# Second- and third-order feature interactions over gathered embeddings with a dense head

A Trainium2 kernel in raw Bass, and a series of changes to it. Each change is traced through the code, then its result is given.

SP loads weights, and Pool gathers 39 embedding rows per sample for four blocks of 128 samples; hand-placed semaphores order the engines. PE, ACT and DVE first fold the interaction weights into `weights`; then, per block, PE transposes the rows, ACT copies them into `xt` and `xd`, and DVE forms pairwise products in `products`. For each of four chunks PE multiplies products by features into the four `ring` PSUM banks, ACT copies these into the two `moments` buffers, and PE weighs them into `z2_bank`, while SP copies selected moments into `second` for the z1 matmuls. Seeding matmuls raise `moments_out` by 8, `moments_ready` by 4, and `moments_freed` and `z_kept` by 2, so that the first waits on free buffers are met. After the last block the dense layers run on PE and ACT, and SP stores the answer.

## The inputs

The reference program's inputs, by name, type and shape:

~~~text
dense_ctx: float32 [512, 16]
ids: int32 [512, 39]
tbl_0: float32 [1250, 64]
tbl_1: float32 [1000, 64]
tbl_2: float32 [1000, 64]
tbl_3: float32 [1000, 64]
tbl_4: float32 [1250, 64]
tbl_5: float32 [12500, 64]
tbl_6: float32 [1250, 64]
tbl_7: float32 [12500, 64]
tbl_8: float32 [12500, 64]
tbl_9: float32 [125000, 64]
tbl_10: float32 [12500, 64]
tbl_11: float32 [1000, 64]
tbl_12: float32 [12500, 64]
tbl_13: float32 [1250, 64]
tbl_14: float32 [12500, 64]
tbl_15: float32 [1000, 64]
tbl_16: float32 [125000, 64]
tbl_17: float32 [1000, 64]
tbl_18: float32 [125000, 64]
tbl_19: float32 [1250, 64]
tbl_20: float32 [1000, 64]
tbl_21: float32 [1000, 64]
tbl_22: float32 [1000, 64]
tbl_23: float32 [1000, 64]
tbl_24: float32 [1000, 64]
tbl_25: float32 [1250, 64]
tbl_26: float32 [1000, 64]
tbl_27: float32 [1000, 64]
tbl_28: float32 [1250, 64]
tbl_29: float32 [1000, 64]
tbl_30: float32 [12500, 64]
tbl_31: float32 [1250, 64]
tbl_32: float32 [1000, 64]
tbl_33: float32 [12500, 64]
tbl_34: float32 [1000, 64]
tbl_35: float32 [1000, 64]
tbl_36: float32 [1000, 64]
tbl_37: float32 [1000, 64]
tbl_38: float32 [1000, 64]
W_top1: float32 [272, 512]
b_top1: float32 [512]
W_top2: float32 [512, 256]
b_top2: float32 [256]
W_top3: float32 [256, 1]
L0_rec_W0: float32 [39, 39, 128]
L0_rec_W1: float32 [39, 128, 128]
~~~

## The kernel

This version passes the check below.

~~~python
FEATURES = 39
DIM = 64
HID = 128
BATCH = 512
BLOCK = 128
BLOCKS = BATCH // BLOCK
HALF = BLOCK // 2
SUB = HALF // 2
WINDOW = 32
GROUP = 8
PAIRS = 400
TOP1 = 512
TOP2 = 256
HALVES = (
    {"X": (0, 7), "M": (7, 6), "Y": (13, 7)},
    {"X": (20, 7), "M": (27, 5), "Y": (32, 7)},
)
FIRST = (0, 20)
COUNT = (20, 19)
SEGMENTS = ("MM", "XX", "XY", "YY", "MX", "MY")
def tri(n, i):
    return i * n - i * (i - 1) // 2
def layout_of_half(half):
    at, start = 0, {}
    for name in SEGMENTS:
        start[name] = at
        n, m = (HALVES[half][g][1] for g in name)
        at += n * (n + 1) // 2 if name[0] == name[1] else n * m
    return start, at
START = [layout_of_half(half)[0] for half in (0, 1)]
ROWS = [layout_of_half(half)[1] for half in (0, 1)]
PAIR_BASE = (0, ROWS[0])
CHUNKS = (
    dict(half=0, lo=0, hi=START[0]["MX"], window=20, own=(0, 0)),
    dict(half=0, lo=START[0]["YY"], hi=ROWS[0], window=7, own=(27, 12)),
    dict(half=1, lo=0, hi=START[1]["MX"], window=0, own=(20, 7)),
    dict(half=1, lo=START[1]["YY"], hi=ROWS[1], window=27, own=(0, 27)),
)
PAIR_ROWS = [c["hi"] - c["lo"] for c in CHUNKS]
CHUNK_ROWS = [c["hi"] - c["lo"] + c["own"][1] for c in CHUNKS]
WRAPPED = 59
MOMENT_TILES = tuple(
    [(3, PAIR_ROWS[3] + 4 * t, 4, 0, 32) for t in range(6)]
    + [(3, PAIR_ROWS[3] + 24, 3, 0, 32)]
    + [(1, PAIR_ROWS[1] + 6 * t, 6, 20, 12) for t in range(2)]
    + [(2, PAIR_ROWS[2], 7, 20, 7)]
)
TILES = len(MOMENT_TILES)
def slot_of(chunk, feature):
    slot = (feature - CHUNKS[chunk]["window"]) % FEATURES
    return slot if slot < WINDOW else None
def group_of(feature):
    half = int(feature >= FIRST[1])
    for name, (first, count) in HALVES[half].items():
        if first <= feature < first + count:
            return half, name, feature - first
def pair_features(half):
    out = []
    for name in SEGMENTS:
        (f, n), (g, m) = (HALVES[half][x] for x in name)
        if name[0] == name[1]:
            out += [(f + i, f + j) for i in range(n) for j in range(i, n)]
        else:
            out += [(f + i, g + j) for i in range(n) for j in range(m)]
    return out
def pieces_of_chunk(chunk):
    c = CHUNKS[chunk]
    out = []
    for name in SEGMENTS:
        row = START[c["half"]][name] - c["lo"]
        if not 0 <= row < PAIR_ROWS[chunk]:
            continue
        (f, n), (g, m) = (HALVES[c["half"]][x] for x in name)
        if name[0] == name[1]:
            out += [(row + tri(n, i), f + i, 1, f + i, n - i) for i in range(n)]
        else:
            out.append((row, f, n, g, m))
    return out
def rows_with(half, name, other):
    group, place = name
    n = HALVES[half][other][1]
    if group == other:
        base = START[half][group * 2]
        out = [(base + tri(n, place), 1, place, n - place)]
        out += [(base + tri(n, j) + place - j, 1, j, 1) for j in range(place)]
    elif group + other in START[half]:
        out = [(START[half][group + other] + place * n, 1, 0, n)]
    else:
        step = HALVES[half][group][1]
        out = [(START[half][other + group] + place, step, 0, n)]
    found = []
    for row, step, first, count in out:
        chunk = 2 * half + int(row >= START[half]["MX"])
        found.append((chunk, row - CHUNKS[chunk]["lo"], step, first, count))
    return found
CROSS = COUNT[0] * COUNT[1]
def extra_of(i):
    half, group, _ = group_of(i)
    if group == "Y":
        return 0, START[half]["YY"]
    if group == "X":
        return START[half]["MX"], ROWS[half] - START[half]["MX"]
    return None
def additions_of(i):
    half, group, place = group_of(i)
    other = 1 - half
    out = []
    for g, (first, _) in HALVES[half].items():
        for chunk, row, step, at, count in rows_with(half, (group, place), g):
            a = first + at - FIRST[half]
            if half == 0:
                source, steps = a * COUNT[1], (COUNT[1], 1)
            else:
                source, steps = a, (1, COUNT[1])
            out.append((source, [(steps[0], count), (steps[1], COUNT[other])],
                        chunk, slot_of(chunk, FIRST[other]), row, [(0, step), (1, 0)]))
    x, m, y = (HALVES[half][g] for g in "XMY")
    start = START[half]
    one, two = 2 * half, 2 * half + 1
    if group == "Y":
        for j in range(m[1]):
            out.append((CROSS + start["MM"] + tri(m[1], j), [(1, m[1] - j)],
                        two, slot_of(two, m[0] + j), start["MY"] - CHUNKS[two]["lo"] + j * y[1] + place, [(1, 0)]))
        for j in range(x[1]):
            out.append((CROSS + start["XX"] + tri(x[1], j), [(1, x[1] - j)],
                        one, slot_of(one, x[0] + j), start["XY"] + j * y[1] + place, [(1, 0)]))
        for chunk, row, step, at, count in rows_with(half, ("Y", place), "Y"):
            out.append((CROSS + start["XY"] + at, [(y[1], x[1]), (1, count)],
                        chunk, slot_of(chunk, x[0]), row, [(1, 0), (0, step)]))
    if group == "X":
        extra = CROSS - start["MX"]
        for chunk, row, step, at, count in rows_with(half, ("X", place), "X"):
            out.append((extra + start["MX"] + at, [(x[1], m[1]), (1, count)],
                        chunk, slot_of(chunk, m[0]), row, [(1, 0), (0, step)]))
        out.append((extra + start["MY"], [(y[1], m[1]), (1, y[1])],
                    one, slot_of(one, m[0]), start["XY"] + place * y[1], [(1, 0), (0, 1)]))
    return out
def build(nc, args):
    import concourse.bass as bass
    from concourse import mybir
    from contextlib import ExitStack
    FP = mybir.dt.float32
    ALU = mybir.AluOpType
    ACT = mybir.ActivationFunctionType
    ctx = ExitStack()
    with ctx:
        def sb(name, shape, dt=FP):
            return ctx.enter_context(nc.sbuf_tensor(name, shape, dt))
        def sem(name):
            return ctx.enter_context(nc.semaphore(name))
        SLOTS = len(CHUNKS) * WINDOW
        shared = sb("shared", [128, SLOTS * 128])
        weights_h = shared[:, :].rearrange("h (s r) -> h s r", r=128)
        products = [shared[:, n * 4096:(n + 1) * 4096].rearrange("p (b r) -> p b r", r=128) for n in range(2)]
        moments = [shared[:, (2 + n) * 4096:(3 + n) * 4096].rearrange("r (c q) -> r c q", c=WINDOW) for n in range(2)]
        weights = sb("weights", [128, SLOTS, 128])
        pair_w = [weights[:, 8 * n:8 * n + 7, :] for n in range(2)]
        pair_sum = weights[:, 16:23, :]
        w1 = sb("w1", [128, FEATURES * 128])
        z1_w = w1[:, 0:TILES * 128].rearrange("p (t h) -> p t h", h=128)
        z1_w2 = w1[:, TILES * 128:2 * TILES * 128].rearrange("p (t h) -> p t h", h=128)
        second = w1[:, 2 * TILES * 128:3 * TILES * 128].rearrange("p (t s) -> p t s", s=128)
        z = w1[:, 3 * TILES * 128:3 * TILES * 128 + 2 * BATCH]
        rows_in = sb("rows_in", [128, (FEATURES + 2) * DIM])
        xt_all = sb("xt", [128, 2 * FEATURES * HALF])
        xt = [xt_all[:, n * FEATURES * HALF:(n + 1) * FEATURES * HALF].rearrange("p (f b) -> p f b", b=HALF) for n in (0, 1)]
        pair_t = xt_all[:, FEATURES * HALF:FEATURES * HALF + PAIRS + CROSS]
        xd = sb("xd", [128, HALF, 2, WRAPPED])
        ids_now = sb("ids_now", [128, FEATURES], mybir.dt.int32)
        gate = sb("gate", [128, 2])
        ident = sb("ident", [128, 128])
        top1_w = rows_in[:, 0:2 * TOP1].rearrange("p (t n) -> p t n", n=TOP1)
        top1_wd = rows_in[0:16, 2 * TOP1:2 * TOP1 + TOP1]
        top2_w = rows_in[:, 3 * TOP1:3 * TOP1 + 4 * TOP2].rearrange("p (t n) -> p t n", n=TOP2)
        hidden1 = xt_all[:, 0:4 * BATCH].rearrange("p (t s) -> p t s", s=BATCH)
        xd_flat = xd[:, :, :, :].rearrange("p b q f -> p (b q f)")
        hidden2 = xd_flat[:, 0:2 * BATCH].rearrange("p (t s) -> p t s", s=BATCH)
        dense = xd_flat[0:16, 2 * BATCH:3 * BATCH]
        answer = xd_flat[0:1, 3 * BATCH:4 * BATCH]
        columns = xd_flat[:, 4 * BATCH:4 * BATCH + 8]
        bank = [ctx.enter_context(nc.psum_tensor(f"bank{n}", [128, 512], FP)) for n in range(8)]
        ring, flip, z2_bank, z1_bank = bank[0:4], bank[4:6], bank[6], bank[7]
        w0_loaded = sem("w0_loaded")
        w1_loaded = sem("w1_loaded")
        ids_loaded = sem("ids_loaded")
        z1w_loaded = sem("z1w_loaded")
        top_loaded = sem("top_loaded")
        second_loaded = [sem(f"second_loaded{c}") for c in range(4)]
        answer_stored = sem("answer_stored")
        ident_set = sem("ident_set")
        gate_passed = sem("gate_passed")
        edges_zeroed = sem("edges_zeroed")
        xd_zeroed = sem("xd_zeroed")
        places_zeroed = sem("places_zeroed")
        gathered = sem("gathered")
        pairs_summed = sem("pairs_summed")
        pairs_flipped = sem("pairs_flipped")
        pairs_ready = sem("pairs_ready")
        direct_a = sem("direct_a")
        direct_b = sem("direct_b")
        placed_a = sem("placed_a")
        placed_b = sem("placed_b")
        extra_done = sem("extra_done")
        added = sem("added")
        turned = sem("turned")
        kept_act = sem("kept_act")
        kept_dve = sem("kept_dve")
        flipped = sem("flipped")
        flip_freed = sem("flip_freed")
        xd_ready = sem("xd_ready")
        products_ready = sem("products_ready")
        moments_out = sem("moments_out")
        moments_ready = sem("moments_ready")
        moments_freed = sem("moments_freed")
        z1w_ready = sem("z1w_ready")
        z1_done = sem("z1_done")
        z_kept = sem("z_kept")
        top_done = sem("top_done")
        top_kept = sem("top_kept")
        CHUNK_TILES = [sum(t[0] == chunk for t in MOMENT_TILES) for chunk in range(4)]
        C_BANKS = SLOTS // 4
        FLIP_BANKS = 10
        GROUPS = HALF // GROUP
        SUB_GROUPS = GROUPS // 2
        BLOCK_GROUPS = len(CHUNKS) * GROUPS
        RING = len(ring)
        FREE_GROUPS = 2 * SUB_GROUPS
        def place_direct(op, tail, i, half, done):
            source = bank[4 * half + i % 4]
            moves = []
            one, two = 2 * half, 2 * half + 1
            if slot_of(one, i) is not None:
                moves.append((one, 0, START[half]["MX"]))
            if slot_of(two, i) is not None:
                own_y = group_of(i)[:2] == (half, "Y")
                moves.append((two, START[half]["YY" if own_y else "MX"], ROWS[half]))
            for n, (chunk, lo, hi) in enumerate(moves):
                row = lo - CHUNKS[chunk]["lo"]
                ins = op(weights_h[:, WINDOW * chunk + slot_of(chunk, i), row:row + hi - lo],
                         source[:, lo:hi], *tail)
                if n == len(moves) - 1:
                    ins.then_inc(done, 1)
        def ap_of(base, offset, axes):
            return bass.AP(base.tensor, base.offset + offset, [list(base.ap[0])] + [list(a) for a in axes])
        block = ctx.enter_context(nc.Block())
        @block.sync
        def _(sp):
            sp.dma_start(pair_w[0], args["pairs_a"].rearrange("(t p) h -> p t h", p=128)).then_inc(w0_loaded, 16)
            sp.dma_start(pair_w[1], args["pairs_b"].rearrange("(t p) h -> p t h", p=128)).then_inc(w0_loaded, 16)
            sp.dma_start(w1[:, :], args["w1"]).then_inc(w1_loaded, 16)
            sp.wait_ge(extra_done, FEATURES)
            sp.dma_start(z1_w, args["z1_a"].rearrange("t p h -> p t h")).then_inc(z1w_loaded, 16)
            sp.dma_start(z1_w2, args["z1_b"].rearrange("t p h -> p t h")).then_inc(z1w_loaded, 16)
            with sp.Fori(0, BLOCKS) as k:
                sp.wait_ge(z_kept, 2 * (k + 1))
                for chunk in (1, 2, 3):
                    sp.wait_ge(moments_ready, RING + BLOCK_GROUPS * k + GROUPS * (chunk + 1))
                    for t, (of, row, n, slot, slots) in enumerate(MOMENT_TILES):
                        if of == chunk:
                            src = moments[chunk % 2][row:row + n, slot:slot + slots, :]
                            sp.dma_start(second[0:n * slots, t, :], src).then_inc(second_loaded[chunk], 16)
            sp.wait_ge(flipped, 1 + FLIP_BANKS * BLOCKS)
            sp.dma_start(top1_w, args["W_top1"][0:256, :].rearrange("(t p) n -> p t n", p=128)).then_inc(top_loaded, 16)
            sp.dma_start(top1_wd, args["W_top1"][256:272, :]).then_inc(top_loaded, 16)
            sp.dma_start(top2_w, args["W_top2"].rearrange("(t p) n -> p t n", p=128)).then_inc(top_loaded, 16)
            sp.wait_ge(moments_out, FREE_GROUPS + BLOCK_GROUPS * BLOCKS)
            sp.dma_start(dense, args["dense_t"]).then_inc(top_loaded, 16)
            sp.dma_start(columns, args["columns"]).then_inc(top_loaded, 16)
            sp.wait_ge(top_kept, 7)
            sp.dma_start(args["out"].rearrange("s o -> o s"), answer).then_inc(answer_stored, 16)
            sp.wait_ge(answer_stored, 16)
        @block.gpsimd
        def _(pool):
            pool.memset(rows_in[:, 0:DIM], 0.0).then_inc(edges_zeroed, 1)
            pool.memset(rows_in[:, (FEATURES + 1) * DIM:], 0.0).then_inc(flipped, 1)
            pool.memset(gate[:, :], 0.0).then_inc(gate_passed, 1)
            pool.memset(ident[:, :], 1.0).then_inc(ident_set, 1)
            pool.wait_ge(ident_set, 1)
            pool.affine_select(out=ident[:, :], in_=ident[:, :], compare_op=ALU.is_equal, fill=0.0,
                               base=0, pattern=[[-1, 128]], channel_multiplier=1).then_inc(ident_set, 1)
            with pool.Fori(0, BLOCKS) as k:
                pool.wait_ge(gate_passed, k + 1)
                pool.wait_ge(flipped, 1 + FLIP_BANKS * k)
                pool.dma_start(ids_now[:, :], args["ids"][bass.ts(k, BLOCK), :]).then_inc(ids_loaded, 16)
                pool.wait_ge(ids_loaded, 16 * (k + 1))
                pool.tensor_tensor(gate[:, 1:2], gate[:, 0:1], gate[:, 0:1], ALU.add).then_inc(gate_passed, 1)
                for f in range(FEATURES):
                    pool.indirect_dma_start(
                        rows_in[:, (f + 1) * DIM:(f + 2) * DIM], None, args[f"tbl_{f}"],
                        bass.IndirectOffsetOnAxis(ap=ids_now[:, f:f + 1], axis=0)).then_inc(gathered, 16)
        @block.scalar
        def _(act):
            for n, width in enumerate((512, PAIRS + CROSS - 512)):
                act.wait_ge(pairs_flipped, n + 1)
                act.activation(pair_t[:, 512 * n:512 * n + width], ring[n][:, 0:width], ACT.Copy).then_inc(pairs_ready, 1)
            act.wait_ge(places_zeroed, 1)
            for i in range(FEATURES):
                act.wait_ge(direct_a, i + 1)
                place_direct(act.activation, (ACT.Copy,), i, 0, placed_a)
            def flip_out(k):
                at = FEATURES * HALF * (k % 2)
                for j in range(FLIP_BANKS):
                    act.wait_ge(flipped, 1 + FLIP_BANKS * k + j + 1)
                    tiles = flip[j % 2][:, :].rearrange("p (t s) -> p t s", s=BLOCK)
                    low, high = int(j == 0), 3 if j == FLIP_BANKS - 1 else 4
                    for part, lo, hi, f, of in ((0, low, 4, 4 * j - 1 + low, 0), (64, 0, high, 4 * j, HALF)):
                        out = xt_all[part:part + 64, bass.ds(at + HALF * f, HALF * (hi - lo))]
                        last = act.activation(out.rearrange("p (t s) -> p t s", s=HALF),
                                              tiles[part:part + 64, lo:hi, of:of + HALF], ACT.Copy)
                    last.then_inc(flip_freed, 1)
            def spread(k):
                at = FEATURES * HALF * (k % 2)
                act.wait_ge(flip_freed, FLIP_BANKS * (k + 1))
                for f, to, n in ((20, 20, 19), (0, 39, 13), (0, 0, 20), (13, 52, 7)):
                    for q in range(2):
                        part = slice(64 * q, 64 * q + 64)
                        rows = xt_all[part, bass.ds(at + HALF * f, HALF * n)].rearrange("p (f b) -> p b f", b=HALF)
                        last = act.activation(xd[part, :, q, to:to + n], rows, ACT.Copy)
                    last.then_inc(xd_ready, 1)
            flip_out(0)
            act.wait_ge(xd_zeroed, 1)
            spread(0)
            for v in range(0, C_BANKS, 2):
                act.wait_ge(turned, v + 1)
                act.activation(weights[:, 4 * v:4 * v + 4, :].rearrange("r s h -> r (s h)"),
                               ring[v % 4][:, :], ACT.Copy).then_inc(kept_act, 1)
            def chunk_out(k, chunk):
                act.wait_ge(moments_freed, 4 * k + chunk + 1)
                if chunk == 3:
                    act.wait_ge(second_loaded[1], 16 * CHUNK_TILES[1] * (k + 1))
                n = CHUNK_ROWS[chunk]
                out = moments[chunk % 2].rearrange("r c (q b) -> r c q b", q=2)
                for g in range(GROUPS):
                    act.wait_ge(moments_out, FREE_GROUPS + BLOCK_GROUPS * k + GROUPS * chunk + g + 1)
                    act.activation(out[0:n, :, :, GROUP * g:GROUP * (g + 1)],
                                   ring[g % 4][0:n, :].rearrange("r (b q c) -> r c q b", b=GROUP, q=2),
                                   ACT.Copy).then_inc(moments_ready, 1)
            def block_out(k, last):
                chunk_out(k, 1)
                chunk_out(k, 2)
                if not last:
                    act.wait_ge(products_ready, 8 * k + 1)
                    flip_out(k + 1)
                chunk_out(k, 3)
                if not last:
                    act.wait_ge(moments_out, FREE_GROUPS + BLOCK_GROUPS * (k + 1))
                    spread(k + 1)
                    act.wait_ge(second_loaded[2], 16 * CHUNK_TILES[2] * (k + 1))
                    chunk_out(k + 1, 0)
                act.wait_ge(moments_freed, 2 + 4 * (k + 1))
                act.activation(z[:, bass.ds(BATCH + BLOCK * k, BLOCK)], z2_bank[:, 0:BLOCK], ACT.Copy).then_inc(z_kept, 1)
                act.wait_ge(z1_done, k + 1)
                act.activation(z[:, bass.ds(BLOCK * k, BLOCK)], z1_bank[:, 0:BLOCK], ACT.Copy).then_inc(z_kept, 1)
            chunk_out(0, 0)
            with act.Fori(0, BLOCKS - 1) as k:
                block_out(k, False)
            block_out(BLOCKS - 1, True)
            act.wait_ge(top_loaded, 80)
            for t in range(4):
                act.wait_ge(top_done, t + 1)
                act.activation(hidden1[:, t, :], ring[t][:, :], ACT.Relu, bias=columns[:, t:t + 1]).then_inc(top_kept, 1)
            for t in range(2):
                act.wait_ge(top_done, t + 5)
                act.activation(hidden2[:, t, :], flip[t][:, :], ACT.Relu, bias=columns[:, 4 + t:5 + t]).then_inc(top_kept, 1)
            act.wait_ge(top_done, 7)
            act.activation(answer, z1_bank[0:1, :], ACT.Copy).then_inc(top_kept, 1)
        @block.vector
        def _(dve):
            for chunk in range(4):
                nc.vector.memset(weights_h[:, WINDOW * chunk:WINDOW * (chunk + 1), PAIR_ROWS[chunk]:], 0.0)
            for half in (0, 1):
                two = 2 * half + 1
                first = slot_of(two, HALVES[half]["Y"][0])
                yy = START[half]["MX"] - START[half]["YY"]
                for lo, hi in ((0, first), (first + 7, WINDOW)):
                    if hi > lo:
                        last = nc.vector.memset(weights_h[:, WINDOW * two + lo:WINDOW * two + hi, 0:yy], 0.0)
            last.then_inc(places_zeroed, 1)
            dve.wait_ge(w0_loaded, 32)
            nc.vector.tensor_tensor(pair_sum, pair_w[0], pair_w[1], ALU.add).then_inc(pairs_summed, 1)
            nc.vector.memset(xd[:, :, :, :].rearrange("p b q f -> p (b q f)"), 0.0).then_inc(xd_zeroed, 1)
            for i in range(FEATURES):
                dve.wait_ge(direct_b, i + 1)
                place_direct(nc.vector.tensor_copy, (), i, 1, placed_b)
            dve.wait_ge(placed_a, FEATURES)
            for i in range(FEATURES):
                dve.wait_ge(extra_done, i + 1)
                if i:
                    dve.wait_ge(added, i)
                else:
                    dve.wait_ge(placed_b, FEATURES)
                moves = additions_of(i)
                for n, (col, axes, chunk, slot, row, steps) in enumerate(moves):
                    source = ap_of(ring[i % 4][:, :], col, axes)
                    place = ap_of(shared[:, :], (WINDOW * chunk + slot) * 128 + row,
                                  [(128 * s + r, count) for (s, r), (_, count) in zip(steps, axes)])
                    ins = nc.vector.tensor_tensor(place, source, place, ALU.add)
                ins.then_inc(added, 1)
            for v in range(1, C_BANKS, 2):
                dve.wait_ge(turned, v + 1)
                nc.vector.tensor_copy(weights[:, 4 * v:4 * v + 4, :].rearrange("r s h -> r (s h)"),
                                      ring[v % 4][:, :]).then_inc(kept_dve, 1)
            dve.wait_ge(z1w_loaded, 32)
            nc.vector.tensor_tensor(z1_w, z1_w, z1_w2, ALU.add).then_inc(z1w_ready, 1)
            def multiply(k, x):
                dve.wait_ge(flip_freed, FLIP_BANKS * (k + 1))
                for chunk in range(4):
                    for s in range(2):
                        dve.wait_ge(moments_out, SUB_GROUPS * (8 * k + 2 * chunk + s + 1))
                        b = slice(SUB * s, SUB * (s + 1))
                        own, count = CHUNKS[chunk]["own"]
                        if count:
                            row = PAIR_ROWS[chunk]
                            nc.vector.tensor_copy(products[s][:, :, row:row + count],
                                                  x[:, own:own + count, b].rearrange("p f b -> p b f"))
                        for row, fa, na, fb, nb in pieces_of_chunk(chunk):
                            out = products[s][:, :, row:row + na * nb].rearrange("p b (i j) -> p b i j", i=na)
                            one, two = x[:, fa:fa + na, b], x[:, fb:fb + nb, b]
                            one = one.rearrange("p (f o) b -> p b f o", o=1).to_broadcast([128, SUB, na, nb])
                            two = two.rearrange("p (o f) b -> p b o f", o=1).to_broadcast([128, SUB, na, nb])
                            last = nc.vector.tensor_tensor(out, one, two, ALU.mult)
                        last.then_inc(products_ready, 1)
            with dve.Fori(0, BLOCKS // 2) as two_blocks:
                multiply(2 * two_blocks, xt[0])
                multiply(2 * two_blocks + 1, xt[1])
        @block.tensor
        def _(pe):
            pe.wait_ge(ident_set, 2)
            pe.wait_ge(pairs_summed, 1)
            for t in range(7):
                n = min(128, PAIRS + CROSS - 128 * t)
                last = nc.tensor.transpose(ring[t // 4][:, 128 * (t % 4):128 * (t % 4) + n],
                                           pair_sum[0:n, t, :], ident[0:n, 0:n])
                if t in (3, 6):
                    last.then_inc(pairs_flipped, 1)
            pe.wait_ge(pairs_ready, 2)
            pe.wait_ge(w1_loaded, 16)
            for i in range(FEATURES):
                for half, placed, done in ((0, placed_a, direct_a), (1, placed_b, direct_b)):
                    if i >= 4:
                        pe.wait_ge(placed, i - 3)
                    col = PAIR_BASE[half]
                    nc.tensor.matmul(bank[4 * half + i % 4][:, 0:ROWS[half]], w1[:, 128 * i:128 * (i + 1)],
                                     pair_t[:, col:col + ROWS[half]], start=True, stop=True).then_inc(done, 1)
            def flip_bank(k, j):
                if j == 0:
                    pe.wait_ge(gathered, 16 * FEATURES * (k + 1))
                for t in range(4 * j, 4 * j + 4):
                    last = nc.tensor.transpose(flip[j % 2][:, BLOCK * (t % 4):BLOCK * (t % 4 + 1)],
                                               rows_in[:, DIM * t:DIM * (t + 2)], ident[:, :])
                return last
            pe.wait_ge(placed_a, FEATURES)
            pe.wait_ge(placed_b, FEATURES)
            for i in range(FEATURES):
                if i >= 4:
                    pe.wait_ge(added, i - 3)
                extra = extra_of(i)
                w = w1[:, 128 * i:128 * (i + 1)]
                last = nc.tensor.matmul(ring[i % 4][:, 0:CROSS], w, pair_t[:, PAIRS:], start=True, stop=True)
                if extra:
                    col = PAIR_BASE[group_of(i)[0]] + extra[0]
                    last = nc.tensor.matmul(ring[i % 4][:, CROSS:CROSS + extra[1]], w, pair_t[:, col:col + extra[1]],
                                            start=True, stop=True)
                last.then_inc(extra_done, 1)
                if i == FEATURES // 2:
                    pe.wait_ge(edges_zeroed, 1)
                    for j in range(FLIP_BANKS):
                        if j >= 2:
                            pe.wait_ge(flip_freed, j - 1)
                        flip_bank(0, j).then_inc(flipped, 1)
            pe.wait_ge(added, FEATURES)
            for v in range(C_BANKS):
                if v >= 4:
                    pe.wait_ge(kept_dve if v % 2 else kept_act, v // 2 - 1)
                for s in range(4 * v, 4 * v + 4):
                    last = nc.tensor.transpose(ring[v % 4][:, 128 * (s % 4):128 * (s % 4 + 1)], weights_h[:, s, :], ident[:, :])
                last.then_inc(turned, 1)
            pe.wait_ge(kept_act, C_BANKS // 2)
            pe.wait_ge(kept_dve, C_BANKS // 2)
            nc.tensor.matmul(z1_bank[0:1, 0:1], ident[:, 0:1], ident[:, 0:1], start=True, stop=True).then_inc(moments_out, FREE_GROUPS)
            nc.tensor.matmul(z1_bank[0:1, 0:1], ident[:, 0:1], ident[:, 0:1], start=True, stop=True).then_inc(moments_freed, 2)
            nc.tensor.matmul(z1_bank[0:1, 0:1], ident[:, 0:1], ident[:, 0:1], start=True, stop=True).then_inc(moments_ready, RING)
            nc.tensor.matmul(z1_bank[0:1, 0:1], ident[:, 0:1], ident[:, 0:1], start=True, stop=True).then_inc(z_kept, 2)
            pe.wait_ge(z1w_ready, 1)
            def take_moments(k, chunk):
                n, window = CHUNK_ROWS[chunk], CHUNKS[chunk]["window"]
                for g in range(GROUPS):
                    s, q = divmod(g, SUB_GROUPS)
                    if q == 0:
                        pe.wait_ge(products_ready, 8 * k + 2 * chunk + s + 1)
                    pe.wait_ge(moments_ready, BLOCK_GROUPS * k + GROUPS * chunk + g + 1)
                    for j in range(GROUP):
                        out = ring[g % 4][0:n, 64 * j:64 * (j + 1)].rearrange("r (q c) -> r q c", q=2)
                        last = nc.tensor.matmul(out, products[s][:, GROUP * q + j, 0:n],
                                                xd[:, GROUP * g + j, :, window:window + WINDOW], start=True, stop=True)
                    last.then_inc(moments_out, 1)
            def weigh(k, chunk, flips):
                n = CHUNK_ROWS[chunk]
                pe.wait_ge(moments_ready, RING + BLOCK_GROUPS * k + GROUPS * (chunk + 1))
                if chunk == 0:
                    pe.wait_ge(z_kept, 2 * (k + 1))
                for c in range(WINDOW):
                    last = nc.tensor.matmul(z2_bank[:, 0:BLOCK], weights[0:n, WINDOW * chunk + c, :],
                                            moments[chunk % 2][0:n, c, :],
                                            start=(chunk == 0 and c == 0), stop=(chunk == 3 and c == WINDOW - 1))
                    if flips and c % 3 == 1 and c // 3 < FLIP_BANKS:
                        j = c // 3
                        pe.wait_ge(flip_freed, FLIP_BANKS * (k + 1) + j - 1)
                        flip_bank(k + 1, j).then_inc(flipped, 1)
                last.then_inc(moments_freed, 1)
            def whole_block(k, last_one):
                pe.wait_ge(xd_ready, 4 * (k + 1))
                take_moments(k, 1)
                weigh(k, 0, False)
                take_moments(k, 2)
                weigh(k, 1, not last_one)
                take_moments(k, 3)
                weigh(k, 2, False)
                if not last_one:
                    pe.wait_ge(xd_ready, 4 * (k + 1) + 2)
                    take_moments(k + 1, 0)
                weigh(k, 3, False)
                for chunk in (1, 2, 3):
                    pe.wait_ge(second_loaded[chunk], 16 * CHUNK_TILES[chunk] * (k + 1))
                for t, (_, _, n, _, slots) in enumerate(MOMENT_TILES):
                    last = nc.tensor.matmul(z1_bank[:, 0:BLOCK], z1_w[0:n * slots, t, :], second[0:n * slots, t, :],
                                            start=(t == 0), stop=(t == TILES - 1))
                last.then_inc(z1_done, 1)
            pe.wait_ge(xd_ready, 2)
            take_moments(0, 0)
            with pe.Fori(0, BLOCKS - 1) as k:
                whole_block(k, False)
            whole_block(BLOCKS - 1, True)
            pe.wait_ge(top_loaded, 80)
            pe.wait_ge(z_kept, 2 + 2 * BLOCKS)
            for t in range(4):
                cols = slice(128 * t, 128 * (t + 1))
                nc.tensor.matmul(ring[t][:, :], top1_w[:, 0, cols], z[:, 0:BATCH], start=True, stop=False)
                nc.tensor.matmul(ring[t][:, :], top1_w[:, 1, cols], z[:, BATCH:2 * BATCH], start=False, stop=False)
                nc.tensor.matmul(ring[t][:, :], top1_wd[:, cols], dense, start=False, stop=True).then_inc(top_done, 1)
            pe.wait_ge(top_kept, 4)
            for t in range(2):
                for s in range(4):
                    last = nc.tensor.matmul(flip[t][:, :], top2_w[:, s, 128 * t:128 * (t + 1)], hidden1[:, s, :],
                                            start=(s == 0), stop=(s == 3))
                last.then_inc(top_done, 1)
            pe.wait_ge(top_kept, 6)
            for s in range(2):
                last = nc.tensor.matmul(z1_bank[0:1, :], columns[:, 6 + s:7 + s], hidden2[:, s, :], start=(s == 0), stop=(s == 1))
            last.then_inc(top_done, 1)
def pair_index():
    zero = FEATURES * FEATURES
    pairs = pair_features(0) + pair_features(1)
    pairs += [(a, b) for a in range(COUNT[0]) for b in range(FIRST[1], FEATURES)]
    one = [a * FEATURES + b for a, b in pairs]
    two = [b * FEATURES + a if a != b else zero for a, b in pairs]
    fill = [zero] * (-len(pairs) % 128)
    return one + fill, two + fill
def moment_index():
    zero = FEATURES * FEATURES
    one, two = [], []
    for chunk, row, n, slot, slots in MOMENT_TILES:
        rows_one, rows_two = [], []
        for r in range(row, row + n):
            x = CHUNKS[chunk]["own"][0] + r - PAIR_ROWS[chunk]
            for s in range(slot, slot + slots):
                f = (CHUNKS[chunk]["window"] + s) % FEATURES
                rows_one.append(x * FEATURES + f)
                both = chunk == 3 and not (x < FIRST[1] and f < FIRST[1])
                rows_two.append(f * FEATURES + x if both else zero)
        fill = [zero] * (128 - n * slots)
        one += rows_one + fill
        two += rows_two + fill
    return one, two
def kernel(**inputs):
    import numpy as np
    import concourse.bacc as bacc
    from concourse import mybir
    from concourse.bass_utils import run_bass_kernel_spmd as run
    nc = bacc.Bacc("TRN2", target_bir_lowering=False, num_devices=1)
    w0 = np.asarray(inputs["L0_rec_W0"]).reshape(FEATURES * FEATURES, HID)
    w0 = np.concatenate([w0, np.zeros((1, HID), w0.dtype)])
    pairs_a, pairs_b = pair_index()
    z1_a, z1_b = moment_index()
    arrays = {
        "ids": inputs["ids"],
        "pairs_a": w0[np.array(pairs_a)],
        "pairs_b": w0[np.array(pairs_b)],
        "z1_a": w0[np.array(z1_a)].reshape(TILES, 128, HID),
        "z1_b": w0[np.array(z1_b)].reshape(TILES, 128, HID),
        "w1": np.asarray(inputs["L0_rec_W1"]).transpose(1, 0, 2).reshape(HID, FEATURES * HID),
        "dense_t": np.asarray(inputs["dense_ctx"]).T,
        "W_top1": inputs["W_top1"],
        "W_top2": inputs["W_top2"],
        "columns": np.concatenate([np.asarray(inputs[n]).reshape(-1, 128) for n in ("b_top1", "b_top2", "W_top3")]).T,
    }
    arrays.update({f"tbl_{f}": inputs[f"tbl_{f}"] for f in range(FEATURES)})
    arrays = {f"in_{n}": np.ascontiguousarray(a) for n, a in arrays.items()}
    args = {n[3:]: nc.dram_tensor(n, a.shape, mybir.dt.from_np(a.dtype), kind="ExternalInput").ap()
            for n, a in arrays.items()}
    args["out"] = nc.dram_tensor("out", (BATCH, 1), mybir.dt.float32, kind="ExternalOutput").ap()
    build(nc, args)
    return run(nc, [arrays], core_ids=[0]).results[0]["out"]
~~~

## The check

Each version is built for the chip and then run in the instruction-level simulator with its race detector on. The run must end, and the outputs must be finite and agree with the reference within bounds. A version can fail by a data race (a PSUM bank conflict among them), a semaphore race, a deadlock, NaN or inf, wrong values, a read of memory that it has not written, or a refusal by the build. The simulator fills memory that was never written with NaN and refuses most reads of bytes that still belong to an earlier tile.

## Change 1, to the kernel above

~~~diff
--- before.py
+++ after.py
@@ -188,7 +188,6 @@
         second_loaded = [sem(f"second_loaded{c}") for c in range(4)]
         answer_stored = sem("answer_stored")
         ident_set = sem("ident_set")
-        gate_passed = sem("gate_passed")
         edges_zeroed = sem("edges_zeroed")
         xd_zeroed = sem("xd_zeroed")
         places_zeroed = sem("places_zeroed")
@@ -252,13 +251,13 @@
             sp.dma_start(z1_w, args["z1_a"].rearrange("t p h -> p t h")).then_inc(z1w_loaded, 16)
             sp.dma_start(z1_w2, args["z1_b"].rearrange("t p h -> p t h")).then_inc(z1w_loaded, 16)
             with sp.Fori(0, BLOCKS) as k:
-                sp.wait_ge(z_kept, 2 * (k + 1))
                 for chunk in (1, 2, 3):
                     sp.wait_ge(moments_ready, RING + BLOCK_GROUPS * k + GROUPS * (chunk + 1))
                     for t, (of, row, n, slot, slots) in enumerate(MOMENT_TILES):
                         if of == chunk:
                             src = moments[chunk % 2][row:row + n, slot:slot + slots, :]
                             sp.dma_start(second[0:n * slots, t, :], src).then_inc(second_loaded[chunk], 16)
+                sp.wait_ge(z1_done, k + 1)
             sp.wait_ge(flipped, 1 + FLIP_BANKS * BLOCKS)
             sp.dma_start(top1_w, args["W_top1"][0:256, :].rearrange("(t p) n -> p t n", p=128)).then_inc(top_loaded, 16)
             sp.dma_start(top1_wd, args["W_top1"][256:272, :]).then_inc(top_loaded, 16)
@@ -273,17 +272,16 @@
         def _(pool):
             pool.memset(rows_in[:, 0:DIM], 0.0).then_inc(edges_zeroed, 1)
             pool.memset(rows_in[:, (FEATURES + 1) * DIM:], 0.0).then_inc(flipped, 1)
-            pool.memset(gate[:, :], 0.0).then_inc(gate_passed, 1)
+            pool.memset(gate[:, 0:1], 0.0)
             pool.memset(ident[:, :], 1.0).then_inc(ident_set, 1)
             pool.wait_ge(ident_set, 1)
             pool.affine_select(out=ident[:, :], in_=ident[:, :], compare_op=ALU.is_equal, fill=0.0,
                                base=0, pattern=[[-1, 128]], channel_multiplier=1).then_inc(ident_set, 1)
             with pool.Fori(0, BLOCKS) as k:
-                pool.wait_ge(gate_passed, k + 1)
                 pool.wait_ge(flipped, 1 + FLIP_BANKS * k)
                 pool.dma_start(ids_now[:, :], args["ids"][bass.ts(k, BLOCK), :]).then_inc(ids_loaded, 16)
                 pool.wait_ge(ids_loaded, 16 * (k + 1))
-                pool.tensor_tensor(gate[:, 1:2], gate[:, 0:1], gate[:, 0:1], ALU.add).then_inc(gate_passed, 1)
+                pool.tensor_tensor(gate[:, 1:2], gate[:, 0:1], gate[:, 0:1], ALU.add)
                 for f in range(FEATURES):
                     pool.indirect_dma_start(
                         rows_in[:, (f + 1) * DIM:(f + 2) * DIM], None, args[f"tbl_{f}"],
~~~

The change drops `gate_passed`, clears only `gate[:, 0:1]`, and has SP wait on `z1_done` at the end of each block instead of `z_kept` at its start. Two things are to be checked: whether Pool's `tensor_tensor` on `gate` is ordered after the memset and its own earlier writes, and whether each block's DMAs into `second` follow the previous block's reads by PE.

Pool's `pool.memset(gate[:, 0:1], 0.0)` carries no increment, but `pool.memset(ident[:, :], 1.0).then_inc(ident_set, 1)` stands behind it and Pool waits for `ident_set`. The Trainium skill's GPSIMD Engine Reference has a core start an instruction only after its share of the one before, so that wait covers column 0.

`gate[:, 1:2]` is written in each of 512 / 128 = 4 trips, and the `pool.tensor_tensor` that writes it now increments nothing. Before the second write Pool waits for `flipped` at 11, one from a `rows_in` memset and ten raised by PE after `gathered` and `ident_set`, and for `ids_loaded` at 32, raised by a DMA. Neither reports that the first add finished, so the two writes of column 1 are unordered.

For `second`, `last.then_inc(z1_done, 1)` sits on PE's tenth z1 matmul and SP waits for `k + 1` before the next block's DMAs; that place holds. On a chip each core would only rewrite its own partitions with the same zero, which nothing reads, but the race detector counts a data race.

Verdict: it fails with a data race.

Result: the version failed with a data race.

~~~text
RaceCondition: Single-core race (core 0)
WRITE(gate) without proper synchronization with prior op WRITE(gate) which is Pool instruction #13, but this WRITE is only synchronized with Pool instructions through #10.
Prior Instruction I-129 :  PL TensorTensor wait:S[ids_loaded]>=R[Pool_tmp_126] out=[dt.float32@gate_set+1:[[2, 128], [1, 1]]] in=[dt.float32@gate_set:[[2, 128], [1, 1]], dt.float32@gate_set:[[2, 128], [1, 1]]] op=AluOpType.add 
Current Instruction I-129 :  PL TensorTensor wait:S[ids_loaded]>=R[Pool_tmp_126] out=[dt.float32@gate_set+1:[[2, 128], [1, 1]]] in=[dt.float32@gate_set:[[2, 128], [1, 1]], dt.float32@gate_set:[[2, 128], [1, 1]]] op=AluOpType.add 
~~~

## Change 2, to the kernel above

~~~diff
--- before.py
+++ after.py
@@ -488,7 +488,8 @@
                     s, q = divmod(g, SUB_GROUPS)
                     if q == 0:
                         pe.wait_ge(products_ready, 8 * k + 2 * chunk + s + 1)
-                    pe.wait_ge(moments_ready, BLOCK_GROUPS * k + GROUPS * chunk + g + 1)
+                    first = max(GROUPS * chunk + g - 3, 0)
+                    pe.wait_ge(moments_ready, BLOCK_GROUPS * k + first)
                     for j in range(GROUP):
                         out = ring[g % 4][0:n, 64 * j:64 * (j + 1)].rearrange("r (q c) -> r q c", q=2)
                         last = nc.tensor.matmul(out, products[s][:, GROUP * q + j, 0:n],
@@ -496,9 +497,9 @@
                     last.then_inc(moments_out, 1)
             def weigh(k, chunk, flips):
                 n = CHUNK_ROWS[chunk]
-                pe.wait_ge(moments_ready, RING + BLOCK_GROUPS * k + GROUPS * (chunk + 1))
+                pe.wait_ge(moments_ready, BLOCK_GROUPS * k + GROUPS * (chunk + 1))
                 if chunk == 0:
-                    pe.wait_ge(z_kept, 2 * (k + 1))
+                    pe.wait_ge(z_kept, 2 * k)
                 for c in range(WINDOW):
                     last = nc.tensor.matmul(z2_bank[:, 0:BLOCK], weights[0:n, WINDOW * chunk + c, :],
                                             moments[chunk % 2][0:n, c, :],
@@ -510,6 +511,7 @@
                 last.then_inc(moments_freed, 1)
             def whole_block(k, last_one):
                 pe.wait_ge(xd_ready, 4 * (k + 1))
+                take_moments(k, 0)
                 take_moments(k, 1)
                 weigh(k, 0, False)
                 take_moments(k, 2)
~~~

The change lowers the `moments_ready` and `z_kept` thresholds in `take_moments` and `weigh`, and adds a `take_moments(k, 0)` call to `whole_block`. Two things are to be checked: whether each chunk is taken once per block, so that `moments_out` matches its waiters, and whether the new thresholds, given PE's seeding increments, keep PE off `ring` banks, `moments` and `z2_bank` still in use.

`take_moments(0, 0)` stands before PE's loop, `whole_block` now opens with `take_moments(k, 0)`, and its `take_moments(k + 1, 0)` remains. Chunk 0 is taken twice per block, so `moments_out` rises by 40 per block against the 32 copies ACT makes. This is a fault, but it begins only inside `whole_block`, after the call before the loop.

In that earlier call group 4 writes `ring[0]` again, which group 0 filled. The new `first` is max(0 + 4 - 3, 0) = 1, so PE waits for `moments_ready` at 1. The seed `.then_inc(moments_ready, RING)` has already put 4 there, so the wait passes with no ACT copy done. The `products_ready` wait at 2 is met by DVE and says nothing about ACT's copy of group 0.

ACT reads `ring[0]`, rows 0 to 125, once `moments_out` reaches 9, which PE's group 0 raises. PE's group 4 can therefore write bank 0 during that read, a same-bank access which the Trainium skill's PSUM page calls a collision. The shortened waits in `weigh` are also too low, but come later.

Verdict: it fails with a data race.

Result: the version failed with a data race.

~~~text
PsumBankConflict: PSUM bank conflict (core 0): PE WRITE(bank0) and the earlier Activation READ(bank0) both use PSUM bank 0, partitions 0-31, and nothing orders them: the earlier instruction is Activation instruction #111 and engine PE is only synchronized with Activation instructions through #110. Two engines may not access one 2048-byte PSUM bank within the same 32-partition quadrant at the same time, reads included and whether or not their bytes overlap (here partitions 0-125 on Activation and 0-125 on PE): the bank is one single-ported RAM per partition and the hardware does not arbitrate. On trn2 the NEFF runs to completion and NRT reports TRAINIUM_NC_ERROR_TYPE_PSUM_COLLISION (NRT_EXEC_COMPLETED_WITH_ERR, code 1004), a colliding read can return corrupted data and a colliding Activation or DVE write is mostly dropped; measured for every pairing of a PE write, an Activation read or write and a DVE read or write in one block, clean across quadrants and across banks. Order the two with a semaphore wait, or put them on different banks. (neuron-cc's scheduler fences such pairs, in a pass concourse does not run; Tile serializes the accesses to each PSUM bank.)
[cut]
~~~

## Change 3, to the kernel above

~~~diff
--- before.py
+++ after.py
@@ -252,7 +252,6 @@
             sp.dma_start(z1_w, args["z1_a"].rearrange("t p h -> p t h")).then_inc(z1w_loaded, 16)
             sp.dma_start(z1_w2, args["z1_b"].rearrange("t p h -> p t h")).then_inc(z1w_loaded, 16)
             with sp.Fori(0, BLOCKS) as k:
-                sp.wait_ge(z_kept, 2 * (k + 1))
                 for chunk in (1, 2, 3):
                     sp.wait_ge(moments_ready, RING + BLOCK_GROUPS * k + GROUPS * (chunk + 1))
                     for t, (of, row, n, slot, slots) in enumerate(MOMENT_TILES):
~~~

The change removes SP's per-block wait on `z_kept` ahead of the DMAs from `moments` into `second`. Two things are to be checked: whether the `moments_ready` wait for chunk 1 by itself orders writes to `second` after PE's z1 matmuls of the previous block, and whether `second_loaded` counts from one block cannot mix with those of the next.

In block k + 1 SP waits, for chunk 1, until `moments_ready` is 4 + 32(k + 1) + 16. The seed supplies 4 and each ACT copy 1, so all eight copies of `chunk_out(k + 1, 1)` must be finished. In ACT's program these stand after `act.wait_ge(z1_done, k + 1)`, near the end of `block_out` for block k. PE raises `z1_done` on its tenth z1 matmul, and the Trainium skill's TensorE page has matmuls complete in program order. Every read of `second` in block k is thus over before SP's next DMA writes there. In block 0, `sp.wait_ge(extra_done, FEATURES)` already covers PE's reads of the `w1` columns under `second`.

`CHUNK_TILES` is [0, 2, 1, 7], so `second_loaded` 1, 2 and 3 rise by 32, 16 and 112 per block. Before the z1 matmuls PE waits for each full count times k + 1, so `z1_done` reaches k + 1 only after every DMA of block k has posted its 16. ACT's block-k waits on `second_loaded` also precede its `z1_done` wait. The next block's DMAs start after all of these, so their counts cannot stand in for earlier ones.

Verdict: it passes the check.

Result: the version passed the check.

## Change 4, to the kernel above

~~~diff
--- before.py
+++ after.py
@@ -259,6 +259,7 @@
                         if of == chunk:
                             src = moments[chunk % 2][row:row + n, slot:slot + slots, :]
                             sp.dma_start(second[0:n * slots, t, :], src).then_inc(second_loaded[chunk], 16)
+                sp.wait_ge(z1_done, k + 1)
             sp.wait_ge(flipped, 1 + FLIP_BANKS * BLOCKS)
             sp.dma_start(top1_w, args["W_top1"][0:256, :].rearrange("(t p) n -> p t n", p=128)).then_inc(top_loaded, 16)
             sp.dma_start(top1_wd, args["W_top1"][256:272, :]).then_inc(top_loaded, 16)
@@ -273,13 +274,12 @@
         def _(pool):
             pool.memset(rows_in[:, 0:DIM], 0.0).then_inc(edges_zeroed, 1)
             pool.memset(rows_in[:, (FEATURES + 1) * DIM:], 0.0).then_inc(flipped, 1)
-            pool.memset(gate[:, :], 0.0).then_inc(gate_passed, 1)
+            pool.memset(gate[:, 0:1], 0.0)
             pool.memset(ident[:, :], 1.0).then_inc(ident_set, 1)
             pool.wait_ge(ident_set, 1)
             pool.affine_select(out=ident[:, :], in_=ident[:, :], compare_op=ALU.is_equal, fill=0.0,
                                base=0, pattern=[[-1, 128]], channel_multiplier=1).then_inc(ident_set, 1)
             with pool.Fori(0, BLOCKS) as k:
-                pool.wait_ge(gate_passed, k + 1)
                 pool.wait_ge(flipped, 1 + FLIP_BANKS * k)
                 pool.dma_start(ids_now[:, :], args["ids"][bass.ts(k, BLOCK), :]).then_inc(ids_loaded, 16)
                 pool.wait_ge(ids_loaded, 16 * (k + 1))
~~~

The change adds a `z1_done` wait at the end of SP's block loop, narrows the `gate` memset to column 0 without an increment, and removes Pool's `gate_passed` wait. Two things are to be checked: whether Pool's repeated `tensor_tensor` on `gate` is ordered after the memset and its own previous write, and whether PE can reach each `z1_done` increment while SP waits there.

After the diff `gate_passed` is raised only by the `.then_inc(gate_passed, 1)` on Pool's `tensor_tensor`, and no line waits for it. The memset of column 0 is still covered, because `pool.wait_ge(ident_set, 1)` waits for the `ident` memset queued behind it, and each core finishes its share in turn.

The add writes `gate[:, 1:2]` in all four trips. In trip 1 Pool waits for `flipped` at 11, from a `rows_in` memset and PE's transposes, and `ids_loaded` at 32, from a DMA. PE in turn waited for `edges_zeroed`, `ident_set` and the gathers' `gathered`; none of these is raised by trip 0's add. An increment without a waiter orders nothing, so the second write of column 1 races with the first. A chip would not be harmed: each core rewrites its own partitions with zero, and nobody reads that column.

At `sp.wait_ge(z1_done, k + 1)`, PE needs `second_loaded` counts of 32, 16 and 112 times k + 1, all from DMAs SP issued before that wait, in this trip and the earlier ones. That wait can be reached; the data race on `gate` remains.

Verdict: it fails with a data race.

Result: the version failed with a data race.

~~~text
RaceCondition: Single-core race (core 0)
WRITE(gate) without proper synchronization with prior op WRITE(gate) which is Pool instruction #13, but this WRITE is only synchronized with Pool instructions through #10.
Prior Instruction I-132 :  PL TensorTensor wait:S[ids_loaded]>=R[Pool_tmp_129] out=[dt.float32@gate_set+1:[[2, 128], [1, 1]]] in=[dt.float32@gate_set:[[2, 128], [1, 1]], dt.float32@gate_set:[[2, 128], [1, 1]]] op=AluOpType.add  update:S[gate_passed]++1
Current Instruction I-132 :  PL TensorTensor wait:S[ids_loaded]>=R[Pool_tmp_129] out=[dt.float32@gate_set+1:[[2, 128], [1, 1]]] in=[dt.float32@gate_set:[[2, 128], [1, 1]], dt.float32@gate_set:[[2, 128], [1, 1]]] op=AluOpType.add  update:S[gate_passed]++1
~~~

## Change 5, to the kernel above

~~~diff
--- before.py
+++ after.py
@@ -490,9 +490,10 @@
                         pe.wait_ge(products_ready, 8 * k + 2 * chunk + s + 1)
                     pe.wait_ge(moments_ready, BLOCK_GROUPS * k + GROUPS * chunk + g + 1)
                     for j in range(GROUP):
-                        out = ring[g % 4][0:n, 64 * j:64 * (j + 1)].rearrange("r (q c) -> r q c", q=2)
-                        last = nc.tensor.matmul(out, products[s][:, GROUP * q + j, 0:n],
-                                                xd[:, GROUP * g + j, :, window:window + WINDOW], start=True, stop=True)
+                        for lo, hi in ((0, 64), (64, n)):
+                            out = ring[g % 4][lo:hi, 64 * j:64 * (j + 1)].rearrange("r (q c) -> r q c", q=2)
+                            last = nc.tensor.matmul(out, products[s][:, GROUP * q + j, lo:hi],
+                                                    xd[:, GROUP * g + j, :, window:window + WINDOW], start=True, stop=True)
                     last.then_inc(moments_out, 1)
             def weigh(k, chunk, flips):
                 n = CHUNK_ROWS[chunk]
~~~

The change splits each moments matmul in `take_moments` into two, over output rows 0 to 64 and 64 to `n`, with the increment on the last. Two things are to be checked: whether the outputs starting at partition 64 of `ring` are legal and leave the other results in the bank intact, and whether the single `moments_out` increment covers both row ranges.

The chunks have `n` = 126, 124, 127 and 125 rows, so the second output covers partitions 64 to `n` - 1, with 60 to 63 rows. The Trainium skill's TensorE page takes the column tile from the output's start partition, which may be 0, 32, 64 or 96, so 64 is legal. The stationary slice `lo:hi` supplies exactly those rows, and `xd` is unchanged. Each `j` fills 64 fp32 columns, and eight of them make one 512-column bank. `start=True` clears only has-written bits, in quadrants 0 and 1 for the first range and 2 and 3 for the second. Every matmul here is its own group, with `stop=True` as well, so no sum depends on those bits and finished data stays.

Each group now has 16 matmuls, and `last` is the upper range at `j` = 7. Matmuls complete in program order on PE, by the same page, so the one `moments_out` increment covers both ranges of all eight. ACT reads `ring[g % 4][0:n, :]` after it, and 0 to 64 with 64 to `n` fills every row. The count stays 8 per chunk, and the `moments_ready` wait still precedes all 16 writes.

Verdict: it passes the check.

Result: the version passed the check.
